# A change to a kernel

A Trainium2 kernel in Tile for eight cores. Each change is traced through the code before it is run; then its result is given, and at the end why.

## The inputs

From the reference program:

~~~python
kernel_name = 'mk_seq_preln_d1_jaxref_r8_476f52'
_drawn_inputs = setup_float32
def setup_float32(seed: int=0):
    np.random.seed(seed)
    _w = jnp.asarray
    def _L0_attn_setup():
        import jax, jax.numpy as jnp
        import numpy as np
        D_MODEL = 256
        GN_EPS = 1e-05
        key = jax.random.key(0)
        ks = jax.random.split(key, 6)
        B, T, D = (4, 256, D_MODEL)
        s = 1.0 / np.sqrt(D)
        return {'x': jax.random.normal(ks[0], (B, T, D), dtype=jnp.float32), 'Wr': jax.random.normal(ks[1], (D, D), dtype=jnp.float32) * s, 'Wk': jax.random.normal(ks[2], (D, D), dtype=jnp.float32) * s, 'Wv': jax.random.normal(ks[3], (D, D), dtype=jnp.float32) * s, 'Wo': jax.random.normal(ks[4], (D, D), dtype=jnp.float32) * s, 'decay': jnp.ones((D,), dtype=jnp.float32) * 0.99, 'gn_weight': jnp.ones((D,), dtype=jnp.float32), 'gn_bias': jnp.zeros((D,), dtype=jnp.float32)}
    _L0_attn_in = _L0_attn_setup()
    def _L0_ffn_setup():
        import jax, jax.numpy as jnp
        import numpy as np
        B, S, D, H = (8, 512, 256, 640)
        def ternarize_weight(w):
            abs_mean = jnp.maximum(jnp.mean(jnp.abs(w)), 1e-05)
            thr = 0.7 * abs_mean
            one = jnp.ones((), dtype=w.dtype)
            q = jnp.where(w > thr, one, jnp.where(w < -thr, -one, jnp.zeros((), dtype=w.dtype)))
            return w + jax.lax.stop_gradient(q * abs_mean - w)
        key = jax.random.key(0)
        k1, k2, k3 = jax.random.split(key, 3)
        x = jax.random.normal(k1, (B, S, D), dtype=jnp.float32)
        w_fc = jax.random.normal(k2, (H, D), dtype=jnp.float32) / np.sqrt(D).astype(np.float32)
        w_proj = jax.random.normal(k3, (D, H), dtype=jnp.float32) / np.sqrt(H).astype(np.float32)
        return {'x': x, 'w_fc': w_fc, 'w_proj': w_proj}
    _L0_ffn_in = _L0_ffn_setup()
    _d = {'L0_attn_x': _L0_attn_in['x'], 'L0_attn_Wr': _L0_attn_in['Wr'], 'L0_attn_Wk': _L0_attn_in['Wk'], 'L0_attn_Wv': _L0_attn_in['Wv'], 'L0_attn_Wo': _L0_attn_in['Wo'], 'L0_attn_decay': _L0_attn_in['decay'], 'L0_attn_gn_weight': _L0_attn_in['gn_weight'], 'L0_attn_gn_bias': _L0_attn_in['gn_bias'], 'L0_ffn_w_fc': _L0_ffn_in['w_fc'], 'L0_ffn_w_proj': _L0_ffn_in['w_proj']}
    _x0 = _d['L0_attn_x']
    _d['L0_attn_x'] = jax.random.normal(jax.random.fold_in(jax.random.key(0), 1), (8, 256, 256), dtype=_x0.dtype)
    del _x0
    return _d
def setup_float32(seed=0):
    import zlib
    import numpy as np
    out = dict(_drawn_inputs(seed))
    spreads = {'L0_attn_decay': (0.9900000095367432, 0.2),
     'L0_attn_gn_weight': (1.0, 0.2),
     'L0_attn_gn_bias': (0.0, 0.1)}
    factors = {}
    for name, (base, spread) in spreads.items():
        noise = np.random.default_rng([zlib.crc32(name.encode()), seed]).standard_normal(out[name].shape)
        drawn = base * np.exp(spread * noise) if base else spread * noise
        out[name] = jnp.asarray(drawn.astype(out[name].dtype))
    for name, factor in factors.items():
        out[name] = (out[name] * factor).astype(out[name].dtype)
    return out
def setup_inputs():
    return {k: jnp.asarray(v).astype(jnp.bfloat16) for k, v in setup_float32(0).items()}
~~~

## The kernel

This version passes the check below.

~~~python
from concourse import mybir
from concourse.libnrt import PhysicalAddress, logical_to_physical_core_id
from concourse.masks import make_identity
from concourse.replica_groups import get_dma_mask_from_physical
BF = mybir.dt.bfloat16
F32 = mybir.dt.float32
ACT = mybir.ActivationFunctionType
ALU = mybir.AluOpType
AX = mybir.AxisListType
STORES = (
    ("sync", 0, 0, 1),
    ("sync", 1, 0, 1),
    ("scalar", 0, 1, 2),
    ("sync", 0, 2, 6),
    ("sync", 0, 6, 8),
    ("scalar", 1, 4, 6),
    ("scalar", 1, 1, 4),
    ("sync", 1, 6, 8),
)
GROUPS = [s[1:] for s in STORES if s[2]]
LN1E10 = 23.025850929940457
LN1E7 = 16.118095550958317
def input_shard_spec():
    ranks = ("core_a", "core_b", "hbm")
    return {
        "L0_attn_x": (ranks, None, None),
        "L0_ffn_w_fc": (ranks, None),
        "L0_ffn_w_proj": (ranks, None),
    }
def route(arm, src_rank):
    root = arm.logical - arm.logical % 8
    src = logical_to_physical_core_id(root + src_rank, arm.node_id_4, trn_type="TRN2")
    dst = logical_to_physical_core_id(root, arm.node_id_4, trn_type="TRN2")
    pa = PhysicalAddress.from_phys(dst, node_id=arm.node_id_4)
    return pa, get_dma_mask_from_physical(src, dst)
def kernel(tc, ins, outs):
    nc = tc.nc
    pid = nc.partition_id()
    out = outs[0]
    V, A, P, T = nc.vector, nc.scalar, nc.gpsimd, nc.tensor
    with tc.sbuf_pool(name="sb", bufs=1) as sb, tc.psum_pool(name="ps", bufs=1) as ps:
        def S(shape, dt, name):
            return sb.tile(shape, dt, name=name)
        def bank(tag, shape, name, dt=F32):
            return ps.tile(shape, dt, name=name, tag=tag)
        every = [S([128, b - a, 256], BF, f"every{n}{a}") for n, a, b in GROUPS]
        res = [S([128, 256], BF, f"res{n}")[:] for n in range(2)]
        mineA = S([128, 2], F32, "mineA")
        everA = S([128, 8, 2], F32, "everA")
        mineF = S([128, 2, 80], BF, "mineF")
        everF = S([128, 2, 8, 80], BF, "everF")
        mineP = S([128, 5, 32], BF, "mineP")
        everP = S([128, 8, 5, 32], BF, "everP")
        with (
            tc.manual_schedule(),
            tc.collective(
                replica_groups=[list(range(8))],
                shared_outs=[everA[:], everF[:], everP[:]] + [e[:] for e in every],
                sems=3 + len(GROUPS),
            ) as cc,
        ):
            def load(name, src, shape, pat, **kw):
                t = S(shape, BF, name)
                nc.sync.dma_start(out=t[:], in_=src.rearrange(pat, **kw) if pat else src)
                return t
            x = load("x", ins["L0_attn_x"][0], [128, 2, 256], "(n p) d -> p n d", p=128)
            wr = load("wr", ins["L0_attn_Wr"], [128, 2, 256], "(n p) d -> p n d", p=128)
            wk = load("wk", ins["L0_attn_Wk"], [128, 2, 256], "(n p) d -> p n d", p=128)
            wv = load("wv", ins["L0_attn_Wv"], [128, 2, 256], "(n p) d -> p n d", p=128)
            dcol = load("dcol", ins["L0_attn_decay"], [128, 2], "(n p) -> p n", p=128)
            wab = S([128, 2, 160], BF, "wab")
            def flatload(queue, i, w):
                queue.dma_start(out=wab[:, i, :], in_=ins["L0_ffn_w_" + w][:, :].flatten().rearrange("(p f) -> p f", p=128))
            flatload(nc.sync, 0, "fc")
            wo = load("wo", ins["L0_attn_Wo"], [128, 2, 256], "(n p) d -> p n d", p=128)
            fc = load("fc", ins["L0_ffn_w_fc"][:, :], [80, 256], None)
            A.preload_act_table_set("natural_log_exp_and_others")
            wide = S([128, 256], BF, "wide")
            V.memset(wide[:], 0.0)
            negb = S([128, 128], BF, "negb")
            V.memset(negb[:], -1.0 / 65536.0)
            posb = S([128, 128], BF, "posb")
            V.memset(posb[:], 1.0 / 65536.0)
            onesw = S([128, 128], F32, "onesw")
            V.memset(onesw[:], 1.0 / 163840.0)
            onec = S([128, 3], BF, "onec")
            for i, c in enumerate((1.0 / 256.0, 1.0, -1.0 / 256.0)):
                V.memset(onec[:, i : i + 1], c)
            ident = S([128, 128], BF, "ident")
            make_identity(nc, ident[:])
            flatload(P, 1, "proj")
            iota = S([128, 256], F32, "iota")
            P.iota(iota[:], pattern=[[-1, 256]], base=0, channel_multiplier=0, allow_small_or_imprecise_dtypes=True)
            pj = S([32, 640], BF, "pj")
            P.dma_start(out=pj[:], in_=ins["L0_ffn_w_proj"][:, :])
            gwc = S([128, 2], BF, "gwc")
            P.dma_start(out=gwc[:], in_=ins["L0_attn_gn_weight"].rearrange("(n p) -> p n", p=128))
            gbc = S([128, 2], BF, "gbc")
            P.dma_start(out=gbc[:], in_=ins["L0_attn_gn_bias"].rearrange("(n p) -> p n", p=128))
            def warm(k, tag, n=128):
                pwarm = bank(tag, [128, 256], "pwarm")
                for _ in range(k):
                    T.matmul(pwarm[:, 0:n], lhsT=ident[:], rhs=wide[:, 0:n], start=True, stop=True)
            st1 = S([128, 2, 6], F32, "st1")
            mv1 = S([128, 2, 2], F32, "mv1")
            lv1 = S([128, 2], F32, "lv1")
            rs1 = S([128, 2], F32, "rs1")
            xn = S([128, 2, 256], BF, "xn")
            du = S([128, 2], F32, "du")
            de = S([128, 2], F32, "de")
            dlg = S([128, 2], F32, "dlg")
            dd = S([128, 2], F32, "dd")
            gg = [S([128, 256], F32, f"gg{m}") for m in range(2)]
            nm1 = S([128, 2], F32, "nm1")
            xnT = S([128, 2, 2, 128], BF, "xnT")
            wkT = S([128, 2, 2, 128], BF, "wkT")
            wvT = S([128, 2, 2, 128], BF, "wvT")
            wrT = S([128, 2, 2, 128], BF, "wrT")
            def flat(t):
                return t[:].rearrange("p a b c -> p (a b) c")
            def transposes(p, blocks):
                for j, b in enumerate(blocks):
                    T.transpose(p[:, j, :], b, ident[:])
            def wblocks(w):
                return [w[:, m, dk * 128 : dk * 128 + 128] for m in range(2) for dk in range(2)]
            def norm(n):
                V.tensor_scalar(out=xn[:, n, :], in0=x[:, n, :], scalar1=mv1[:, n, 0:1], scalar2=rs1[:, n : n + 1], op0=ALU.subtract, op1=ALU.mult)
            for n in range(2):
                V.bn_stats(out=st1[:, n, :], in_=x[:, n, :])
            for n in range(2):
                V.bn_aggr(out=mv1[:, n, :], in_=st1[:, n, :])
            warm(9, "B3")
            pwr = [bank(("B2", "B1")[m], [128, 2, 128], f"pwr{m}", BF) for m in range(2)]
            for m in range(2):
                transposes(pwr[m], wblocks(wr)[2 * m : 2 * m + 2])
            pwk = bank("B3", [128, 4, 128], "pwk", BF)
            transposes(pwk, wblocks(wk))
            pwv = bank("B4", [128, 4, 128], "pwv", BF)
            transposes(pwv, wblocks(wv))
            for n in range(2):
                A.activation(out=lv1[:, n : n + 1], in_=mv1[:, n, 1:2], func=ACT.Ln, bias=1e-5)
            for n in range(2):
                A.activation(out=rs1[:, n : n + 1], in_=lv1[:, n : n + 1], func=ACT.Exp, scale=-0.5)
            P.tensor_scalar(out=nm1[:], in0=mv1[:, :, 0], scalar1=-1.0, scalar2=1.0, op0=ALU.mult, op1=ALU.mult)
            V.tensor_copy(out=wrT[:, 0], in_=pwr[0][:])
            norm(0)
            norm(1)
            V.tensor_reduce(out=mineA[:], in_=wab[:], axis=AX.X, op=ALU.add, apply_absolute_value=True)
            woT = S([128, 2, 256], BF, "woT")
            woG = S([128, 2, 256], BF, "woG")
            xc = S([128, 2, 256], BF, "xc")
            def xcentre(n):
                P.tensor_scalar(out=xc[:, n, :], in0=x[:, n, :], scalar1=1.0, scalar2=nm1[:, n : n + 1], op0=ALU.mult, op1=ALU.add)
            xcentre(0)
            cc.remote_dma_broadcast_einops(everA[:], mineA[:], remote_sem=cc.sems[0], repeat="R p f -> S p R f")
            cc.wait_inc(cc.sems[0], 16, acquire=[everA[:]])
            xcentre(1)
            A.activation(out=du[:], in_=dcol[:], func=ACT.Relu, bias=LN1E7)
            A.copy(out=wrT[:, 1], in_=pwr[1][:])
            A.activation(out=de[:], in_=du[:], func=ACT.Exp, scale=-1.0, bias=LN1E7)
            A.copy(out=wkT[:, 0], in_=pwk[:, 0:2])
            A.activation(out=dlg[:], in_=de[:], func=ACT.Ln, bias=1.0)
            A.copy(out=wkT[:, 1], in_=pwk[:, 2:4])
            pxn = [bank("B5", [128, 2, 128], "pxn0", BF), bank("B6", [128, 2, 128], "pxn1", BF)]
            for n in range(2):
                transposes(pxn[n], [xn[:, n, dk * 128 : dk * 128 + 128] for dk in range(2)])
            V.tensor_copy(out=xnT[:, 0], in_=pxn[0][:])
            V.tensor_copy(out=xnT[:, 1], in_=pxn[1][:])
            V.tensor_copy(out=flat(wvT), in_=pwv[:])
            pwo = [bank(("B7", "B1")[m], [128, 2, 128], f"pwo{m}", BF) for m in range(2)]
            for m in range(2):
                transposes(pwo[m], [wo[:, q, m * 128 : m * 128 + 128] for q in range(2)])
            pws = bank("B0", [128, 2], "pws")
            for m in range(2):
                for q in range(2):
                    T.matmul(pws[:, m : m + 1], lhsT=wo[:, q, m * 128 : m * 128 + 128], rhs=onec[:, 2:3], start=(q == 0), stop=(q == 1))
            A.activation(out=gg[0][:], in_=iota[:], func=ACT.Exp, scale=dlg[:, 0:1], bias=LN1E10)
            A.activation(out=gg[1][:], in_=iota[:], func=ACT.Exp, scale=dlg[:, 1:2], bias=LN1E10)
            A.activation(out=dd[:], in_=dlg[:], func=ACT.Exp, scale=-1.0)
            def project(wT, m, tag, name):
                p = bank(tag, [128, 256], name)
                for dk in range(2):
                    T.matmul(p[:], lhsT=wT[:, m, dk, :], rhs=xnT[:, :, dk, :], start=(dk == 0), stop=(dk == 1))
                return p
            gwf = S([128, 2], F32, "gwf")
            P.tensor_copy(out=gwf[:], in_=gwc[:])
            pk0 = project(wkT, 0, "B2", "pk0")
            pk1 = project(wkT, 1, "B3", "pk1")
            pr0 = project(wrT, 0, "B5", "pr0")
            pv0 = project(wvT, 0, "B4", "pv0")
            pr1 = project(wrT, 1, "B6", "pr1")
            kg = [S([128, 256], F32, f"kg{m}") for m in range(2)]
            kvg = [S([128, 256], F32, f"kvg{m}") for m in range(2)]
            ss = [S([128, 256], BF, f"ss{m}") for m in range(2)]
            r = [S([128, 256], BF, f"r{m}") for m in range(2)]
            o = [S([128, 2, 128], BF, f"o{m}") for m in range(2)]
            def vkg(m, pk):
                V.scalar_tensor_tensor(out=kg[m][:], in0=gg[m][:], scalar=1.0, in1=pk[:], op0=ALU.min, op1=ALU.mult)
            def vkvg(m, pv):
                V.tensor_tensor(out=kvg[m][:], in0=kg[m][:], in1=pv[:], op=ALU.mult)
            def vscan(m):
                V.tensor_tensor_scan(out=ss[m][:], data0=dd[:, m : m + 1].broadcast_to([128, 256]), data1=kvg[m][:], initial=0.0, op0=ALU.mult, op1=ALU.add)
            def vout(m):
                V.tensor_tensor(out=o[m][:], in0=ss[m][:].rearrange("p (n t) -> p n t", n=2), in1=r[m][:].rearrange("p (n t) -> p n t", n=2), op=ALU.mult)
            nwb = S([128, 2], F32, "nwb")
            prs = (pr0, pr1)
            def gate(m, step):
                p = prs[m]
                kw = (dict(func=ACT.Relu, bias=40.0), dict(func=ACT.Exp, scale=-1.0, bias=40.0), dict(func=ACT.Ln, bias=1.0), dict(func=ACT.Exp, scale=-1.0))[step]
                A.activation(out=(r[m] if step == 3 else p)[:], in_=p[:], **kw)
            V.tensor_copy(out=woT[:, 0], in_=pwo[0][:].rearrange("p b c -> p (b c)"))
            A.copy(out=nwb[:], in_=pws[:])
            A.copy(out=woT[:, 1], in_=pwo[1][:].rearrange("p b c -> p (b c)"))
            pv1 = project(wvT, 1, "B7", "pv1")
            pw = bank("B0", [128, 320], "pw", BF)
            for dk in range(2):
                T.transpose(pw[:, dk * 80 : dk * 80 + 80], fc[:, dk * 128 : dk * 128 + 128], ident[0:80, 0:80])
            for h in range(5):
                T.transpose(pw[:, 160 + h * 32 : 160 + h * 32 + 32], pj[:, h * 128 : h * 128 + 128], ident[0:32, 0:32])
            vkg(0, pk0)
            vkg(1, pk1)
            vkvg(0, pv0)
            for m, step in ((0, 0), (0, 1), (1, 0), (0, 2), (1, 1), (0, 3), (1, 2), (1, 3)):
                gate(m, step)
            nwbb = S([128, 2], BF, "nwbb")
            P.tensor_copy(out=nwbb[:], in_=nwb[:])
            nwg = S([128, 2], F32, "nwg")
            P.tensor_tensor(out=nwg[:], in0=nwb[:], in1=gwf[:], op=ALU.mult)
            e4 = S([128, 4, 2], F32, "e4")
            e2 = S([128, 2, 2], F32, "e2")
            e1 = S([128, 2], F32, "e1")
            P.tensor_tensor(out=e4[:], in0=everA[:, 0:4], in1=everA[:, 4:8], op=ALU.add)
            P.tensor_tensor(out=e2[:], in0=e4[:, 0:2], in1=e4[:, 2:4], op=ALU.add)
            P.tensor_tensor(out=e1[:], in0=e2[:, 0], in1=e2[:, 1], op=ALU.add)
            for m in range(2):
                P.tensor_scalar(out=woG[:, m, :], in0=woT[:, m, :], scalar1=gwf[:, m : m + 1], scalar2=nwg[:, m : m + 1], op0=ALU.mult, op1=ALU.add)
            woS = S([128, 2, 256], BF, "woS")
            for m in range(2):
                P.tensor_scalar(out=woS[:, m, :], in0=woT[:, m, :], scalar1=gwf[:, m : m + 1], scalar2=1.0, op0=ALU.mult, op1=ALU.mult)
            thr = S([128, 2], F32, "thr")
            am1 = S([128, 2], F32, "am1")
            neg = [S([128, 160], BF, f"neg{i}") for i in range(2)]
            sc = S([128, 1], F32, "sc")
            ptot = bank("B1", [128, 2], "ptot")
            T.matmul(ptot[:], lhsT=onesw[:], rhs=e1[:], start=True, stop=True)
            pC = bank("B2", [128, 256], "pC")
            for m in range(2):
                T.matmul(pC[:], lhsT=gbc[:, m : m + 1].broadcast_to([128, 128]), rhs=woT[:, m, :], start=(m == 0), stop=(m == 1))
            pxc = [bank(("B4", "B7")[n], [128, 2, 128], f"pxc{n}") for n in range(2)]
            for n in range(2):
                for q in range(2):
                    T.matmul(pxc[n][:, q, :], lhsT=xc[:, n, q * 128 : q * 128 + 128], rhs=ident[:], start=True, stop=False)
                    for m in range(2):
                        gb = gbc[:, m : m + 1].broadcast_to([128, 128])
                        T.matmul(pxc[n][:, q, :], lhsT=woT[:, m, q * 128 : q * 128 + 128], rhs=gb, start=False, stop=False)
                        T.matmul(pxc[n][:, q, :], lhsT=nwbb[:, m : m + 1].broadcast_to([128, 128]), rhs=gb, start=False, stop=(m == 1))
            pB = bank("B5", [128, 256], "pB")
            for m in range(2):
                T.matmul(pB[:], lhsT=negb[:], rhs=woG[:, m, :], start=(m == 0), stop=(m == 1))
            xcT = [S([128, 2, 128], BF, f"xcT{n}") for n in range(2)]
            def negative(i):
                V.tensor_scalar(out=neg[i][:], in0=pw[:, i * 160 : i * 160 + 160], scalar1=-1.0, scalar2=thr[:, i : i + 1], op0=ALU.mult, op1=ALU.is_gt)
            def ternary(i, mine):
                V.scalar_tensor_tensor(out=mine[:].rearrange("p a b -> p (a b)"), in0=pw[:, i * 160 : i * 160 + 160], scalar=thr[:, i : i + 1], in1=neg[i][:], op0=ALU.is_gt, op1=ALU.subtract)
            vkvg(1, pv1)
            vscan(0)
            V.tensor_scalar(out=thr[:], in0=ptot[:], scalar1=1e-5, scalar2=0.7, op0=ALU.max, op1=ALU.mult)
            vscan(1)
            vout(0)
            negative(0)
            vout(1)
            pT = bank("B3", [128, 2, 2, 128], "pT")
            def outproj(m):
                for n in range(2):
                    for q in range(2):
                        T.matmul(pT[:, n, q, :], lhsT=woG[:, m, q * 128 : q * 128 + 128], rhs=o[m][:, n, :], start=(m == 0 and n == 0 and q == 0), stop=False)
            stat = S([128, 2], BF, "stat")
            sq = [S([128, 2, 128], BF, f"sq{m}") for m in range(2)]
            psum = bank("B1", [128, 1], "psum")
            def squares(m):
                with nc.allow_low_precision(reason="128 rounded parts of one sum"):
                    A.activation(out=sq[m][:], in_=o[m][:], func=ACT.Square, accum_out=stat[:, m : m + 1])
            def sums(m):
                for n in range(2):
                    T.matmul(psum[:], lhsT=o[m][:, n, :], rhs=onec[:, 1:2], start=(m == 0 and n == 0), stop=(m == 1 and n == 1))
            cB = S([128, 256], BF, "cB")
            A.copy(out=cB[:], in_=pC[:])
            squares(0)
            squares(1)
            nB = S([128, 256], BF, "nB")
            A.copy(out=nB[:], in_=pB[:])
            A.copy(out=xcT[1][:], in_=pxc[1][:])
            sums(0)
            outproj(0)
            sums(1)
            outproj(1)
            sumb = S([128, 1], BF, "sumb")
            ternary(0, mineF)
            cc.remote_dma_broadcast_einops(everF[:], mineF[:], remote_sem=cc.sems[1], repeat="R p a b -> S p a R b")
            cc.wait_inc(cc.sems[1], 16, acquire=[everF[:]])
            P.tensor_scalar(out=am1[:], in0=thr[:], scalar1=1.0 / 0.7, scalar2=1.0, op0=ALU.mult, op1=ALU.mult)
            P.tensor_scalar(out=sc[:], in0=am1[:, 0:1], scalar1=am1[:, 0:1], scalar2=am1[:, 1:2], op0=ALU.mult, op1=ALU.mult)
            xg = S([128, 2, 256], F32, "xg")
            for n in range(2):
                P.tensor_tensor(out=xg[:, n, :], in0=x[:, n, :], in1=cB[:], op=ALU.add)
            V.tensor_copy(out=sumb[:], in_=psum[:])
            pmu = bank("B1", [128, 2], "pmu")
            T.matmul(pmu[:, 0:1], lhsT=posb[:], rhs=sumb[:], start=True, stop=True)
            T.matmul(pmu[:, 1:2], lhsT=negb[:], rhs=sumb[:], start=True, stop=True)
            pE = bank("B2", [128, 1], "pE")
            for m in range(2):
                T.matmul(pE[:], lhsT=posb[:], rhs=stat[:, m : m + 1], start=(m == 0), stop=(m == 1))
            pO = [bank(("B6", "B5")[n], [128, 256], f"pO{n}") for n in range(2)]
            def tokens(n):
                for m in range(2):
                    T.matmul(pO[n][:], lhsT=o[m][:, n, :], rhs=woS[:, m, :], start=(m == 0), stop=False)
            tokens(0)
            for n in range(2):
                for q in range(2):
                    T.matmul(pT[:, n, q, :], lhsT=nB[:, q * 128 : q * 128 + 128], rhs=sumb[:].broadcast_to([128, 128]), start=False, stop=(n == 1 and q == 1))
            tokens(1)
            V.tensor_copy(out=xcT[0][:], in_=pxc[0][:])
            msq = S([128, 1], F32, "msq")
            V.tensor_scalar(out=msq[:], in0=pmu[:, 0:1], scalar1=pmu[:, 1:2], scalar2=1e-5, op0=ALU.mult, op1=ALU.add)
            nmu = S([128, 1], BF, "nmu")
            V.tensor_copy(out=nmu[:], in_=pmu[:, 1:2])
            negative(1)
            isc = S([128, 1], F32, "isc")
            V.reciprocal(out=isc[:], in_=sc[:])
            ternary(1, mineP)
            cc.remote_dma_broadcast_einops(everP[:], mineP[:], remote_sem=cc.sems[2], repeat="R p a b -> S p R a b")
            cc.wait_inc(cc.sems[2], 16, acquire=[everP[:]])
            lgv = S([128, 1], F32, "lgv")
            std = S([128, 1], F32, "std")
            rstd = S([128, 1], F32, "rstd")
            A.activation(out=lgv[:], in_=pE[:], func=ACT.Ln, bias=msq[:])
            A.activation(out=std[:], in_=lgv[:], func=ACT.Exp, scale=0.5)
            A.activation(out=rstd[:], in_=lgv[:], func=ACT.Exp, scale=-0.5)
            for n in range(2):
                for m in range(2):
                    T.matmul(pO[n][:], lhsT=nmu[:].broadcast_to([128, 128]), rhs=woS[:, m, :], start=False, stop=(m == 1))
            fcT = everF[:].rearrange("p a r b -> p a (r b)")
            y = [S([128, 2, 128], BF, f"y{n}") for n in range(2)]
            ysq = [S([128, 2, 128], BF, f"ysq{n}") for n in range(2)]
            def vy(n):
                V.scalar_tensor_tensor(out=y[n][:], in0=xcT[n][:], scalar=std[:], in1=pT[:, n], op0=ALU.mult, op1=ALU.add)
            vy(0)
            vy(1)
            for n in range(2):
                V.tensor_tensor(out=ysq[n][:], in0=y[n][:], in1=y[n][:], op=ALU.mult)
            ev = S([128, 1], F32, "ev")
            eva = S([128, 1], F32, "eva")
            P.tensor_scalar(out=ev[:], in0=std[:], scalar1=std[:], scalar2=1e-5, op0=ALU.mult, op1=ALU.mult)
            P.tensor_scalar(out=eva[:], in0=ev[:], scalar1=isc[:], scalar2=1.0, op0=ALU.mult, op1=ALU.mult)
            tt = [S([128, 256], BF, f"tt{n}") for n in range(2)]
            x1 = [S([128, 256], F32, f"x1{n}") for n in range(2)]
            for n in range(2):
                A.activation(out=tt[n][:], in_=pO[n][:], func=ACT.Identity, scale=rstd[:])
                P.tensor_tensor(out=x1[n][:], in0=xg[:, n, :], in1=tt[n][:], op=ALU.add)
            chunks = ((0, 2), (2, 2), (4, 1))
            tags = (("B1", "B2", "B4"), ("B7", "B0", "B6"))
            hid = [[S([128, nh, 128], BF, f"hid{n}{h0}") for h0, nh in chunks] for n in range(2)]
            rl = [[S([128, nh, 128], BF, f"rl{n}{h0}") for h0, nh in chunks] for n in range(2)]
            def variances():
                pV = bank("B5", [128, 2], "pV")
                for n in range(2):
                    for q in range(2):
                        T.matmul(pV[:, n : n + 1], lhsT=ysq[n][:, q, :], rhs=onec[:, 0:1], start=(q == 0), stop=(q == 1))
                return pV
            for n in range(2):
                for i, (h0, nh) in enumerate(chunks):
                    if n == 1 and i == 2:
                        pV = variances()
                    p = bank(tags[n][i], [128, nh, 128], f"ph{n}{h0}")
                    for h in range(nh):
                        for dk in range(2):
                            T.matmul(p[:, h, :], lhsT=fcT[:, dk, (h0 + h) * 128 : (h0 + h) * 128 + 128], rhs=y[n][:, dk, :], start=(dk == 0), stop=(dk == 1))
                    A.activation(out=rl[n][i][:], in_=p[:], func=ACT.Relu)
            def square(n, i):
                V.tensor_tensor(out=hid[n][i][:], in0=rl[n][i][:], in1=rl[n][i][:], op=ALU.mult)
            ve2 = S([128, 2], F32, "ve2")
            f2 = S([128, 2], F32, "f2")
            for i in range(3):
                square(0, i)
            V.tensor_scalar(out=ve2[:], in0=pV[:], scalar1=isc[:], scalar2=eva[:], op0=ALU.mult, op1=ALU.add)
            square(1, 0)
            V.reciprocal(out=f2[:], in_=ve2[:])
            square(1, 1)
            square(1, 2)
            for n in range(2):
                pf = bank(("B3", "B1")[n], [128, 256], f"pf{n}")
                order = [(i, h) for i in range(3) for h in range(chunks[i][1])]
                for j, (i, h) in enumerate(order):
                    T.matmul(pf[:], lhsT=hid[n][i][:, h, :], rhs=everP[:, :, chunks[i][0] + h, :], start=(j == 0), stop=(j == 4))
                V.scalar_tensor_tensor(out=res[n], in0=pf[:], scalar=f2[:, n : n + 1], in1=x1[n][:], op0=ALU.mult, op1=ALU.add)
            for arm in tc.SwitchCoreId([mybir.EngineType.Pool]):
                rank = arm.logical % 8
                pa, mask = route(arm, rank)
                if rank:
                    for n in range(2):
                        for g, (m, a, b) in enumerate(GROUPS):
                            if m == n and a <= rank < b:
                                cc.remote_dma(every[g][:, rank - a, :], res[n], remote_sem=cc.sems[3 + g], pid=pa.pnc, routing_id=pa.rid, dma_engine_mask=mask)
                else:
                    cc.wait_entry_barrier(synchronizes=[e[:] for e in every])
                    for g, (n, a, b) in enumerate(GROUPS):
                        inc = sum(route(arm, r)[1].bit_count() for r in range(a, b))
                        cc.wait_inc(cc.sems[3 + g], inc, acquire=[every[g][:]])
        for eng, n, a, b in STORES:
            src = every[GROUPS.index((n, a, b))][:] if a else res[n].rearrange("p (b d) -> p b d", b=1)
            getattr(nc, eng).dma_start(out=out[a:b, n * 128 : n * 128 + 128, :].rearrange("b p d -> p b d"), in_=src, cond=(pid == 0))
~~~

## The check

Each version is built for the chip and then run in the instruction-level simulator with its race detector on. The run must end, and the outputs must be finite and agree with the reference within bounds. A version can fail by a data race, a semaphore race, a deadlock, NaN or inf, wrong values, a read of memory that it has not written, or a refusal by the build. The simulator fills memory that was never written with NaN and refuses most reads of bytes that still belong to an earlier tile. Tile gives a tile its slot at its first write; tiles of one tag take their slots in the order in which the code first writes them, while other ready work may be reordered; a deadlock over slots is found when the kernel is built. The race detector takes semaphore waits and drains, with what follows from them, as order. Queue order serves between TensorE's matmuls and transposes, except in the row-tile case below; on another engine it does not order a compute instruction's write after an earlier compute instruction's read, whatever the distance. It also counts as data races, when nothing orders them, two engines on one PSUM bank and 32-partition quadrant, reads included; two matmuls from different row tiles of one tiling mode into one bank and quadrant; and two Pool instructions in which different Q7 cores both read or both write the same 16 partitions, the cores being counted from each operand's start partition. A wait on an engine's compute instruction covers its earlier compute instructions. Most reads of SBUF or PSUM bytes last written under another tensor's name are refused, padding included.

## Change 1, to the kernel above

~~~diff
--- before.py
+++ after.py
@@ -1,6 +1,5 @@
 from concourse import mybir
 from concourse.libnrt import PhysicalAddress, logical_to_physical_core_id
-from concourse.masks import make_identity
 from concourse.replica_groups import get_dma_mask_from_physical
 BF = mybir.dt.bfloat16
 F32 = mybir.dt.float32
@@ -87,7 +86,9 @@
             for i, c in enumerate((1.0 / 256.0, 1.0, -1.0 / 256.0)):
                 V.memset(onec[:, i : i + 1], c)
             ident = S([128, 128], BF, "ident")
-            make_identity(nc, ident[:])
+            diag = S([128, 128], F32, "diag")
+            P.iota(diag[:], pattern=[[1, 128]], base=0, channel_multiplier=-1, allow_small_or_imprecise_dtypes=True)
+            V.tensor_scalar(out=ident[:], in0=diag[:], scalar1=0.0, scalar2=None, op0=ALU.is_equal)
             flatload(P, 1, "proj")
             iota = S([128, 256], F32, "iota")
             P.iota(iota[:], pattern=[[-1, 256]], base=0, channel_multiplier=0, allow_small_or_imprecise_dtypes=True)
@@ -167,13 +168,6 @@
             V.tensor_copy(out=xnT[:, 0], in_=pxn[0][:])
             V.tensor_copy(out=xnT[:, 1], in_=pxn[1][:])
             V.tensor_copy(out=flat(wvT), in_=pwv[:])
-            pwo = [bank(("B7", "B1")[m], [128, 2, 128], f"pwo{m}", BF) for m in range(2)]
-            for m in range(2):
-                transposes(pwo[m], [wo[:, q, m * 128 : m * 128 + 128] for q in range(2)])
-            pws = bank("B0", [128, 2], "pws")
-            for m in range(2):
-                for q in range(2):
-                    T.matmul(pws[:, m : m + 1], lhsT=wo[:, q, m * 128 : m * 128 + 128], rhs=onec[:, 2:3], start=(q == 0), stop=(q == 1))
             A.activation(out=gg[0][:], in_=iota[:], func=ACT.Exp, scale=dlg[:, 0:1], bias=LN1E10)
             A.activation(out=gg[1][:], in_=iota[:], func=ACT.Exp, scale=dlg[:, 1:2], bias=LN1E10)
             A.activation(out=dd[:], in_=dlg[:], func=ACT.Exp, scale=-1.0)
@@ -184,9 +178,21 @@
                 return p
             gwf = S([128, 2], F32, "gwf")
             P.tensor_copy(out=gwf[:], in_=gwc[:])
-            pk0 = project(wkT, 0, "B2", "pk0")
-            pk1 = project(wkT, 1, "B3", "pk1")
-            pr0 = project(wrT, 0, "B5", "pr0")
+            pwo = [bank(("B7", "B1")[m], [128, 2, 128], f"pwo{m}", BF) for m in range(2)]
+            def wotransposes(m):
+                transposes(pwo[m], [wo[:, q, m * 128 : m * 128 + 128] for q in range(2)])
+            wotransposes(0)
+            early = ((wkT, 0, "B2", "pk0"), (wkT, 1, "B3", "pk1"), (wrT, 0, "B5", "pr0"))
+            pk0, pk1, pr0 = [bank(tag, [128, 256], name) for _, _, tag, name in early]
+            for n in range(2):
+                for p, (wT, m, _, _) in zip((pk0, pk1, pr0), early):
+                    for dk in range(2):
+                        T.matmul(p[:, n * 128 : n * 128 + 128], lhsT=wT[:, m, dk, :], rhs=xnT[:, n, dk, :], start=(dk == 0), stop=(dk == 1))
+            wotransposes(1)
+            pws = bank("B0", [128, 2], "pws")
+            for m in range(2):
+                for q in range(2):
+                    T.matmul(pws[:, m : m + 1], lhsT=wo[:, q, m * 128 : m * 128 + 128], rhs=onec[:, 2:3], start=(q == 0), stop=(q == 1))
             pv0 = project(wvT, 0, "B4", "pv0")
             pr1 = project(wrT, 1, "B6", "pr1")
             kg = [S([128, 256], F32, f"kg{m}") for m in range(2)]
@@ -209,6 +215,7 @@
                 kw = (dict(func=ACT.Relu, bias=40.0), dict(func=ACT.Exp, scale=-1.0, bias=40.0), dict(func=ACT.Ln, bias=1.0), dict(func=ACT.Exp, scale=-1.0))[step]
                 A.activation(out=(r[m] if step == 3 else p)[:], in_=p[:], **kw)
             V.tensor_copy(out=woT[:, 0], in_=pwo[0][:].rearrange("p b c -> p (b c)"))
+            gate(0, 0)
             A.copy(out=nwb[:], in_=pws[:])
             A.copy(out=woT[:, 1], in_=pwo[1][:].rearrange("p b c -> p (b c)"))
             pv1 = project(wvT, 1, "B7", "pv1")
@@ -220,7 +227,7 @@
             vkg(0, pk0)
             vkg(1, pk1)
             vkvg(0, pv0)
-            for m, step in ((0, 0), (0, 1), (1, 0), (0, 2), (1, 1), (0, 3), (1, 2), (1, 3)):
+            for m, step in ((0, 1), (1, 0), (0, 2), (1, 1), (0, 3), (1, 2), (1, 3)):
                 gate(m, step)
             nwbb = S([128, 2], BF, "nwbb")
             P.tensor_copy(out=nwbb[:], in_=nwb[:])
@@ -239,6 +246,8 @@
                 P.tensor_scalar(out=woS[:, m, :], in0=woT[:, m, :], scalar1=gwf[:, m : m + 1], scalar2=1.0, op0=ALU.mult, op1=ALU.mult)
             thr = S([128, 2], F32, "thr")
             am1 = S([128, 2], F32, "am1")
+            nthr = S([128, 2], F32, "nthr")
+            under = S([128, 160], F32, "under")
             neg = [S([128, 160], BF, f"neg{i}") for i in range(2)]
             sc = S([128, 1], F32, "sc")
             ptot = bank("B1", [128, 2], "ptot")
@@ -259,12 +268,18 @@
                 T.matmul(pB[:], lhsT=negb[:], rhs=woG[:, m, :], start=(m == 0), stop=(m == 1))
             xcT = [S([128, 2, 128], BF, f"xcT{n}") for n in range(2)]
             def negative(i):
-                V.tensor_scalar(out=neg[i][:], in0=pw[:, i * 160 : i * 160 + 160], scalar1=-1.0, scalar2=thr[:, i : i + 1], op0=ALU.mult, op1=ALU.is_gt)
+                w = pw[:, i * 160 : i * 160 + 160]
+                if i == 0:
+                    A.activation(out=under[:], in_=w, func=ACT.Relu, scale=-1.0, bias=nthr[:, 0:1])
+                    A.activation(out=neg[0][:], in_=under[:], func=ACT.Sign)
+                else:
+                    V.tensor_scalar(out=neg[i][:], in0=w, scalar1=-1.0, scalar2=thr[:, i : i + 1], op0=ALU.mult, op1=ALU.is_gt)
             def ternary(i, mine):
                 V.scalar_tensor_tensor(out=mine[:].rearrange("p a b -> p (a b)"), in0=pw[:, i * 160 : i * 160 + 160], scalar=thr[:, i : i + 1], in1=neg[i][:], op0=ALU.is_gt, op1=ALU.subtract)
             vkvg(1, pv1)
             vscan(0)
             V.tensor_scalar(out=thr[:], in0=ptot[:], scalar1=1e-5, scalar2=0.7, op0=ALU.max, op1=ALU.mult)
+            P.tensor_scalar(out=nthr[:], in0=thr[:], scalar1=-1.0, scalar2=1.0, op0=ALU.mult, op1=ALU.mult)
             vscan(1)
             vout(0)
             negative(0)
@@ -283,13 +298,10 @@
             def sums(m):
                 for n in range(2):
                     T.matmul(psum[:], lhsT=o[m][:, n, :], rhs=onec[:, 1:2], start=(m == 0 and n == 0), stop=(m == 1 and n == 1))
-            cB = S([128, 256], BF, "cB")
-            A.copy(out=cB[:], in_=pC[:])
             squares(0)
             squares(1)
             nB = S([128, 256], BF, "nB")
             A.copy(out=nB[:], in_=pB[:])
-            A.copy(out=xcT[1][:], in_=pxc[1][:])
             sums(0)
             outproj(0)
             sums(1)
@@ -300,14 +312,12 @@
             cc.wait_inc(cc.sems[1], 16, acquire=[everF[:]])
             P.tensor_scalar(out=am1[:], in0=thr[:], scalar1=1.0 / 0.7, scalar2=1.0, op0=ALU.mult, op1=ALU.mult)
             P.tensor_scalar(out=sc[:], in0=am1[:, 0:1], scalar1=am1[:, 0:1], scalar2=am1[:, 1:2], op0=ALU.mult, op1=ALU.mult)
-            xg = S([128, 2, 256], F32, "xg")
-            for n in range(2):
-                P.tensor_tensor(out=xg[:, n, :], in0=x[:, n, :], in1=cB[:], op=ALU.add)
             V.tensor_copy(out=sumb[:], in_=psum[:])
+            V.tensor_copy(out=xcT[0][:], in_=pxc[0][:])
             pmu = bank("B1", [128, 2], "pmu")
             T.matmul(pmu[:, 0:1], lhsT=posb[:], rhs=sumb[:], start=True, stop=True)
             T.matmul(pmu[:, 1:2], lhsT=negb[:], rhs=sumb[:], start=True, stop=True)
-            pE = bank("B2", [128, 1], "pE")
+            pE = bank("B4", [128, 1], "pE")
             for m in range(2):
                 T.matmul(pE[:], lhsT=posb[:], rhs=stat[:, m : m + 1], start=(m == 0), stop=(m == 1))
             pO = [bank(("B6", "B5")[n], [128, 256], f"pO{n}") for n in range(2)]
@@ -319,7 +329,6 @@
                 for q in range(2):
                     T.matmul(pT[:, n, q, :], lhsT=nB[:, q * 128 : q * 128 + 128], rhs=sumb[:].broadcast_to([128, 128]), start=False, stop=(n == 1 and q == 1))
             tokens(1)
-            V.tensor_copy(out=xcT[0][:], in_=pxc[0][:])
             msq = S([128, 1], F32, "msq")
             V.tensor_scalar(out=msq[:], in0=pmu[:, 0:1], scalar1=pmu[:, 1:2], scalar2=1e-5, op0=ALU.mult, op1=ALU.add)
             nmu = S([128, 1], BF, "nmu")
@@ -336,6 +345,9 @@
             A.activation(out=lgv[:], in_=pE[:], func=ACT.Ln, bias=msq[:])
             A.activation(out=std[:], in_=lgv[:], func=ACT.Exp, scale=0.5)
             A.activation(out=rstd[:], in_=lgv[:], func=ACT.Exp, scale=-0.5)
+            A.copy(out=xcT[1][:], in_=pxc[1][:])
+            cB = S([128, 256], BF, "cB")
+            A.copy(out=cB[:], in_=pC[:])
             for n in range(2):
                 for m in range(2):
                     T.matmul(pO[n][:], lhsT=nmu[:].broadcast_to([128, 128]), rhs=woS[:, m, :], start=False, stop=(m == 1))
@@ -354,8 +366,10 @@
             P.tensor_scalar(out=eva[:], in0=ev[:], scalar1=isc[:], scalar2=1.0, op0=ALU.mult, op1=ALU.mult)
             tt = [S([128, 256], BF, f"tt{n}") for n in range(2)]
             x1 = [S([128, 256], F32, f"x1{n}") for n in range(2)]
+            xg = S([128, 2, 256], F32, "xg")
             for n in range(2):
                 A.activation(out=tt[n][:], in_=pO[n][:], func=ACT.Identity, scale=rstd[:])
+                P.tensor_tensor(out=xg[:, n, :], in0=x[:, n, :], in1=cB[:], op=ALU.add)
                 P.tensor_tensor(out=x1[n][:], in0=xg[:, n, :], in1=tt[n][:], op=ALU.add)
             chunks = ((0, 2), (2, 2), (4, 1))
             tags = (("B1", "B2", "B4"), ("B7", "B0", "B6"))
~~~

### Trace

1. The hunks, in order.
- Import of `make_identity` dropped.
- `ident` now comes from a Pool iota into `diag` [128,128] F32 and a VectorE compare.
- The `pwo` transposes (B7, B1) and `pws` (B0) move down. `pk0`, `pk1`, `pr0` (B2, B3, B5) are written per token half.
- `gate(0, 0)` moves ahead of the `nwb` copy.
- `nthr`, `under` are new, and `negative(0)` goes to ScalarE.
- `nthr` is made on Pool.
- The `cB`, `xcT[1]` copies and `xg` move later. The `xcT[0]` copy moves earlier. `pE` goes from B2 to B4.

2. Identity. `pattern=[[1, 128]], base=0, channel_multiplier=-1` gives j - p: partition 0 holds 0..127, partition 64 holds -64..63, partition 127 holds -127..0. These are exact in fp32. `scalar1=0.0 ... op0=ALU.is_equal` gives 1.0 only at j = p, written as bf16. Is the operand form legal? Both tensors are SBUF, and the single-operation form names `scalar2=None` with no `op1`. The Trainium skill does not say how the builder defaults it; no printed line conflicts with it. The first reader is `warm(9, "B3")`, through the same name `ident`, after a VectorE write of all 128 columns. Pool's iota waits on nothing, so no cycle arises.

3. Split projections. For n=0, `p[:, 0:128]` takes dk=0 with start, dk=1 with stop, for pk0, pk1, pr0 in turn. For n=1 it is columns 128:256. Does the second start in a bank spoil the first half? The PSUM page of the Trainium skill states that a first matmul clears written bits over the bank, not data. Half 0 has had both dk terms by then, so it needs no more accumulation. Half 1: dk=0 overwrites, dk=1 adds. No foreign start falls between, since pk0, pk1, pr0 lie in three banks. The old `rhs=xnT[:, :, dk, :]` put n outer, so `n * 128` is the same column order. Values are equal.

4. Slots at this place. B2: pwr0 is freed by the VectorE `wrT[:, 0]` copy. B3: pwk is freed by ScalarE's two `wkT` copies. B5: pxn0 is freed by the VectorE `xnT[:, 0]` copy. All precede the projections and wait on nothing after them. B7 is fresh for pwo0. B1: pwo1 waits for `A.copy(out=wrT[:, 1], in_=pwr[1][:])`, which stands before the gg activations. B0's first tile is pws. `wotransposes(1)` writes pwo1 before `A.copy(out=woT[:, 1]...)` reads it.

5. `gate(0, 0)`. ScalarE now waits for pr0 before reading pws and pwo1. Could TensorE need those copies first? TensorE's order is pwo0, pk0/pk1/pr0, pwo1, pws, pv0, pr1. pr0 comes ahead of anything held by the later copies. pv1 (B7) waits for VectorE's `woT[:, 0]`; pw (B0) waits for `nwb`. No cycle. `prs` and `gate` are defined above the call, and the remaining list drops (0,0), so each of the eight gate steps still runs once and in order per m.

6. `negative(0)`. ScalarE forms relu(-w - thr), with `nthr` = -thr, then Sign: positive gives 1, zero gives 0. That equals -w > thr, since rounding the fused sum of fp32 inputs does not change its sign at these sizes. The operands are a bf16 PSUM read at unit step, a [128,1] fp32 bias and an SBUF output: all legal. Is Sign in the active set? The ScalarE page lists cheap functions as filler in every set and says the back end otherwise places a load before an activation that needs one. Whether `preload_act_table_set` itself objects is not printed.

7. Bank B0 under two engines. ScalarE reads pw for `under`, and VectorE reads pw in `ternary(0)`, also a conflict when both are reads. What orders them? `ternary(0)` takes `in1=neg[i][:]`, written by the Sign activation. That activation reads `under`, so VectorE's wait covers the earlier PSUM read. VectorE's `negative(1)` and `ternary(1)` come after `ternary(0)`. VectorE reads no pw before. The pw writer is TensorE, and ScalarE depends on it by data. ph12 in B0 waits for the tile's release. Closed by the `neg[0]` dependency.

8. The loop ptot → thr → nthr → neg. Pool: e4, e2, e1, woG, woS, then nthr, then the everF broadcast. thr needs ptot, ptot needs e1, already earlier on Pool. nthr therefore never waits on a later Pool instruction. Does VectorE get to thr without ScalarE's negative? `vkvg(1, pv1)`, `vscan(0)`, thr need pv1 and dd: yes. ScalarE has finished all gates before `under`, so `vout(0)` and `vout(1)` are free and `squares` follow. The mineF broadcast waits for `ternary(0)`, which waits for Sign, which waits for nthr, earlier on Pool. No circle.

9. B4: pwv, pv0, pxc0, pE, ph04. pE's first write needs pxc0 released by `V.tensor_copy(out=xcT[0][:]...)`, now right after sumb. That copy needs only the pxc0 matmuls. TensorE writes pmu after sumb, then pE; VectorE meets msq only after the copy. Had the copy stayed after msq, its order would still matter less than a cycle; here it is plainly ahead. lgv frees pE for ph04.

10. B2: pC is held until the `cB` copy, then goes to ph02. ScalarE reaches cB after lgv, std, rstd and `xcT[1]`; those need pE, msq, pxc1, all from TensorE work ahead of the hidden matmuls. B7: pxc1 is freed by the `xcT[1]` copy, long before ph10. `vy(1)` on VectorE waits for `xcT[1]`, which waits for nothing from vy. The tt activations follow cB and need pO, complete after the nmu matmuls, also ahead of ph00.

11. `xg` is now written in the loop before x1 reads the same n: trip 0 `xg[:, 0]` then x1[0], trip 1 likewise. cB is written earlier on ScalarE. x is never overwritten. Pool operands all start at partition 0, so Q7 core k always touches its own 16 partitions; no cross-core hazard. New SBUF space is about 1.2 KiB: small growth.

12. Removed waits: the old cB and xcT[1] copies stood before nB. nB reads pB in B5 and pO1 takes B5 after it, unaffected. Remote semaphores and their counts are untouched.

13. Weighing: no race, cycle or value change follows from the lines. The riskiest new access is ScalarE's read of pw in B0 beside VectorE's, closed by `in1=neg[i][:]`. What remains open is the builder's acceptance of Sign and `scalar2=None`. The forecast is a pass.

Verdict before the run: it passes the check (chance of passing: 84 in 100).

### Result

The version passed the check.

## Why change 1 passed

A near version deadlocked:

~~~text
concourse.bass_interp.DeadlockException: Deadlock detected!
Tile pE_412 (needed by I-413, InstMatmult from kernel.py::321) is waiting for a slot of tag 'B2' of pool 'ps' (bufs=1); all of that tag's slots are held by pC_342.
If the tiles on a line above must be live at the same time, raise bufs= for their tag or give some of them another tag.
Core 0, ins I-414, InstMatmult from kernel.py::321 deadlocked waiting for instruction I-413, InstMatmult from kernel.py::321 to start in instruction I-414
Core 0, ins I-417, InstMatmult from kernel.py::325 deadlocked waiting for instruction I-414, InstMatmult from kernel.py::321 to start in instruction I-417
[cut]
~~~

From that version to this one:

~~~diff
--- before.py
+++ after.py
@@ -314,8 +314,9 @@
             P.tensor_scalar(out=sc[:], in0=am1[:, 0:1], scalar1=am1[:, 0:1], scalar2=am1[:, 1:2], op0=ALU.mult, op1=ALU.mult)
             V.tensor_copy(out=sumb[:], in_=psum[:])
+            V.tensor_copy(out=xcT[0][:], in_=pxc[0][:])
             pmu = bank("B1", [128, 2], "pmu")
             T.matmul(pmu[:, 0:1], lhsT=posb[:], rhs=sumb[:], start=True, stop=True)
             T.matmul(pmu[:, 1:2], lhsT=negb[:], rhs=sumb[:], start=True, stop=True)
-            pE = bank("B2", [128, 1], "pE")
+            pE = bank("B4", [128, 1], "pE")
             for m in range(2):
                 T.matmul(pE[:], lhsT=posb[:], rhs=stat[:, m : m + 1], start=(m == 0), stop=(m == 1))
@@ -329,5 +330,4 @@
                     T.matmul(pT[:, n, q, :], lhsT=nB[:, q * 128 : q * 128 + 128], rhs=sumb[:].broadcast_to([128, 128]), start=False, stop=(n == 1 and q == 1))
             tokens(1)
-            V.tensor_copy(out=xcT[0][:], in_=pxc[0][:])
             msq = S([128, 1], F32, "msq")
             V.tensor_scalar(out=msq[:], in0=pmu[:, 0:1], scalar1=pmu[:, 1:2], scalar2=1e-5, op0=ALU.mult, op1=ALU.add)
~~~

The place where a near version broke is the slot of `pE`. Change 1 moves `A.copy(out=cB[:], in_=pC[:])` behind the ScalarE activation `lgv`, which reads `pE`. `pC` therefore keeps B2 until `pE` has been computed.

`pE = bank("B4", [128, 1], "pE")` keeps it right. B4's earlier tile is `pxc0`, whose only reader is the VectorE copy into `xcT[0]`. That copy now stands right after the `sumb` copy and needs neither `pE` nor `lgv`, so B4 comes free.

The near version had `pE` in B2. Its message names the pair: `pE_412`, needed by I-413, waits for tag 'B2', held by `pC_342`. The cycle, from the code, is: the matmul into `pE` waits for the `cB` copy; that copy stands behind `lgv` in ScalarE's order; `lgv` waits for `pE`. In the kernel before change 1, the `cB` copy stood before `squares(0)`, so B2 was released early.

The rule, from the message read with the code, is that a tag with bufs=1 serves its next tile only after the last reader of the former one. The near version got no program, so nothing of it reaches a chip. B4 with the copy left in its old place was not run.

The trace in hindsight. Steps 9 and 10 decided it: `pE` takes B4 after the `xcT[0]` copy, and `pC` holds B2 until after `lgv`.

Step 9 is false in "Had the copy stayed after msq": the old copy stood directly before `msq`, after `tokens(1)`.

Step 12 is false in "the old cB and xcT[1] copies stood before nB": only `cB` did; the `xcT[1]` copy followed `nB`.

Step 13 names pw in B0 as the riskiest access; the near run broke at a slot instead, that of `pE`.

The pass settles the open doubts over `scalar2=None` and Sign for the build and the simulator. Steps 2 and 6 left those to the builder's unprinted behaviour.

To carry over. When the last read of a PSUM tile moves later on an engine, check that the next tile of its one-slot tag is not needed by an instruction ahead of that read on the same engine.
